# A change to a kernel

A Trainium2 kernel in Tile. Each change is traced through the code before it is run; then its result is given, and at the end why.

## The inputs

From the reference program:

~~~python
kernel_name = 'mk_xattn_ffn_d2_seqx_r4_c2a5bc'
~~~

The reference program's inputs, by name, type and shape:

~~~text
x: float32 [2, 1024, 256]
ctx_768: float32 [2, 77, 192]
mask_BxS2_bk0: bool [2, 77]
L0_xattn_ln_x_g: float32 [192]
L0_xattn_ln_x_b: float32 [192]
L0_xattn_ln_l_g: float32 [256]
L0_xattn_ln_l_b: float32 [256]
L0_xattn_qn_g: float32 [64]
L0_xattn_kn_g: float32 [64]
L0_xattn_Wq: float32 [256, 256]
L0_xattn_Wkv: float32 [512, 192]
L0_xattn_Wlkv: float32 [512, 256]
L0_xattn_Wo: float32 [256, 256]
L0_xattn_bo: float32 [256]
L0_ffn_W1: float32 [1024, 256]
L0_ffn_b1: float32 [1024]
L0_ffn_W2: float32 [256, 1024]
L0_ffn_b2: float32 [256]
L0_ffn_scale: float32 []
L1_xattn_Wq: float32 [256, 512]
L1_xattn_Wk: float32 [192, 512]
L1_xattn_Wv: float32 [192, 512]
L1_xattn_Wo: float32 [512, 256]
L1_xattn_bo: float32 [256]
L1_ffn_router_w: float32 [8, 256]
L1_ffn_w1: float32 [8, 256, 1024]
L1_ffn_b1: float32 [8, 1024]
L1_ffn_w2: float32 [8, 1024, 256]
L1_ffn_b2: float32 [8, 256]
~~~

## The kernel

This version passes the check below. Parts that the changes do not touch are left out, as marked.

~~~python
from contextlib import ExitStack
import concourse.bass as bass
import concourse.tile as tile
from concourse import bass_utils, mybir
from concourse._compat import with_exitstack
F32 = mybir.dt.float32
F32R = mybir.dt.float32r
F16 = mybir.dt.float16
BF16 = mybir.dt.bfloat16
I32 = mybir.dt.int32
U8 = mybir.dt.uint8
AF = mybir.ActivationFunctionType
ALU = mybir.AluOpType
AX = mybir.AxisListType
PSUM = bass.MemoryType.PSUM
DRAM = bass.MemoryType.DRAM
NB = 2
S = 1024
D = 256
NT = 8
NC0 = 78
NK0 = NC0 + S
CQ = 86
CAP = 257
C_LNG, C_LNB, C_QG, C_KG, C_B1F, C_B1M, C_B2M, C_XG, C_XB = 0, 2, 4, 5, 6, 14, 78, 94, 96
NVEC = 98
K_ID, K_VEC, K_TRI, K_BLK, K_IOTA, K_EDG, K_TOK, K_PAD, K_TP1 = 0, 128, 226, 354, 482, 570, 578, 586, 590
NCON = 598
SCH = tuple((128 * c, min(128, 616 - 128 * c)) for c in range(5))
class HL:
    def __init__(self, hi, lo):
        self.hi, self.lo = hi, lo
    def __getitem__(self, k):
        return HL(self.hi[k], self.lo[k])
@with_exitstack
def kernel_body(ctx, tc, x, ctxp, ctxT, mcol, mrow, wqkv, wkv, wo0, w1t, w2t, wq1t, wk1, wv1, wo1,
# ... lines 37 to 39 left out
    V, A, G = nc.vector, nc.scalar, nc.gpsimd
    def pools(stack, side="left"):
        def f(name, bufs, **kw):
            with tc.using_default_side(side):
                return stack.enter_context(tc.tile_pool(name=name, bufs=bufs, reuse_waits="tile", **kw))
        return f
    pool = pools(ctx)
    const = pool("const", 1)
    small = pool("small", 3)
    xp = pool("xp", 1)
    dramp = ctx.enter_context(tc.tile_pool(name="dram", bufs=1, space=DRAM))
    P = {}
    pin = tc.keep_in_program_order
    def psum(stack, **bufs):
        for tag, (w, n) in bufs.items():
            P[tag] = (stack.enter_context(tc.tile_pool(name="ps_" + tag, bufs=n, space=PSUM, reuse_waits="tile")), w)
    def ps(name="ps", tag="ps"):
        p, w = P[tag]
        return p.tile([128, 512] if w == 1 else [128, w, 512], F32, tag=tag, name=name)
    def dump(name, ap):
        if name in dbg:
            nc.sync.dma_start(dbg[name], ap)
    xs = [xp.tile([128, NT, D], F32, name=f"x{b}") for b in range(NB)]
    xv = x.rearrange("(b t p) d -> b p t d", p=128, t=NT)
    nc.sync.dma_start(xs[0][:, 0:4, :], xv[0][:, 0:4, :])
    con = const.tile([128, NCON], F32, name="con")
# ... lines 66 to 68 left out
    rowb = const.tile([128, 3, 256], F32, name="rowb")
    dig = const.tile([128, 8], I32, name="dig")
    scl = const.tile([128, 1], F32, name="scl")
    def split(hi, lo, src, eng=None):
        A.copy(hi, src)
        (eng or V).tensor_tensor(lo, src, hi.bitcast(F32), ALU.subtract)
    def load_hl(p, src, shape, name, rawp, tag=None, eng=None, q=None, rawtag="raw"):
        raw = rawp.tile(shape, F32, name=name + "w", tag=rawtag)
        (q or nc.sync).dma_start(raw, src)
        hi = p.tile(shape, F32R, name=name + "h", tag=(tag or name) + "h")
        G.dma_start(hi, src)
        lo = p.tile(shape, F32R, name=name + "l", tag=(tag or name) + "l")
        (eng or V).tensor_tensor(lo, raw, hi.bitcast(F32), ALU.subtract)
        return HL(hi, lo)
    def mm(o, lhsT, rhs, start=True, stop=True):
        nc.tensor.matmul(o, lhsT=lhsT, rhs=rhs, start=start, stop=stop)
    def mm3(o, a, b, start=True, stop=True):
        mm(o, a.hi, b.hi, start, False)
        mm(o, a.hi, b.lo, False, False)
        mm(o, a.lo, b.hi, False, stop)
    def rsqrt(v, n, p=128, name="rs"):
        t = small.tile([p, n], I32, name=name + "i", tag=f"rsi{n}")
# ... lines 91 to 93 left out
        for i in range(3):
            a = small.tile([p, n], F32, name=name + "a", tag=f"rsa{n}")
            V.tensor_tensor(a, y, y, ALU.mult)
            V.scalar_tensor_tensor(a, a, -0.5, v, ALU.mult, ALU.mult)
            z = small.tile([p, n], F32, name=name + "y", tag=f"rsy{n}")
# ... lines 99 to 101 left out
    def ln_stats(src, n, p=128, twice=False, name="ln"):
        st = small.tile([p, n, 6], F32, name=name + "st", tag=f"lnst{n}")
        mv = small.tile([p, n, 2], F32, name=name + "mv", tag=f"lnmv{n}")
# ... lines 105 to 107 left out
        v = small.tile([p, n], F32, name=name + "v", tag=f"lnv{n}")
# ... lines 109 to 113 left out
        nm = small.tile([p, n], F32, name=name + "nm", tag=f"lnnm{n}")
        V.scalar_tensor_tensor(nm, mv[:, :, 0], -1.0, r, ALU.mult, ALU.mult)
        return mv, r, nm
    def ln_row(dst, src, st, i, eng=None):
        mv, r, nm = st
        if eng is V:
            V.tensor_scalar(dst, src, mv[:, i, 0:1], r[:, i:i + 1], ALU.subtract, ALU.mult)
        else:
            A.activation(dst, src, AF.Identity, bias=nm[:, i:i + 1], scale=r[:, i:i + 1])
    def ln_T(p, X, st, hf, off, name, affine=None, tag="xT", eng=None, bufs=None):
        hi = p.tile([128, 2, 512], F32R, name=name + "h", tag=tag + "h", bufs=bufs)
        lo = p.tile([128, 2, 512], F32R, name=name + "l", tag=tag + "l", bufs=bufs)
        xn = []
        for k in range(4):
            t = p.tile([128, D], F32, name=name + "n", tag="xn", bufs=4)
            ln_row(t, X[:, hf * 4 + k, :], st, hf * 4 + k - off, V if eng == "mix" and k % 2 == 0 else eng)
            xn.append(t)
        for c in range(2):
# ... lines 132 to 136 left out
            else:
                g, bb = affine(c)
                f = p.tile([128, 512], F32, name=name + "f", tag=tag + "f")
# ... lines 140 to 143 left out
    def add_row(b, i):
        for t in range(NT):
            G.tensor_tensor(xs[b][:, t, :], xs[b][:, t, :], rowb[:, i, :], ALU.add)
    sA, sB = ExitStack(), ExitStack()
    poolA, poolB = pools(sA, "right"), pools(sB)
    wp = poolB("w0", 1)
    q0p = poolB("q0", 1)
# ... lines 151 to 154 left out
    ap = poolA("a0", 1)
    s0 = ExitStack()
    cp = pools(s0)("c0", 1)
    kc = wA.tile([128, 2, 4, NC0], F32R, name="kc")
    cv = wA.tile([NC0, 2, 256], F32, name="cv")
    kcp = wA.tile([128, 2, 2, NC0], F32, name="kcp")
    keep = cp.tile([128, 2, NC0], F32, name="keep")
    drop = wA.tile([128, 2, NC0], F32, name="drop")
    W = HL(wA.tile([128, 2, 768], F32R, name="wqkvh"), wA.tile([128, 2, 768], F32R, name="wqkvl"))
    wraw = cp.tile([128, 2, 768], F32, name="wqkvr")
    cx = cp.tile([NC0, 2, 192], F32, name="cx")
    nc.sync.dma_start(cx, ctxp.rearrange("b p d -> p b d"))
    nc.sync.dma_start(wraw, wqkv.rearrange("(c p) n -> p c n", p=128))
    Wcr = cp.tile([96, 2, 512], F32, name="wkvr")
    A.dma_start(Wcr, wkv.rearrange("(c p) n -> p c n", p=96))
    nc.sync.dma_start(xs[0][:, 4:8, :], xv[0][:, 4:8, :])
    mc8 = wp.tile([NC0, 2], U8, name="mc8")
    nc.sync.dma_start(mc8, mcol)
    mr8 = cp.tile([128, 2 * NC0], U8, name="mr8")
    nc.sync.dma_start(mr8, mrow.rearrange("a n -> (a n)").partition_broadcast(128))
    Wor = cp.tile([128, 2, 256], F32, name="wor")
    ones = wp.tile([1, 128], F32, name="ones")
    G.memset(ones, 1.0)
    zerob = wp.tile([1, 260], BF16, name="zerob")
    G.memset(zerob, 0.0)
    qg = wp.tile([128, 1], F32, name="qg")
    mbias = wp.tile([NC0, 2], F32, name="mbias")
    vsc = wp.tile([128, 2], F32, name="vsc")
    def affA(c):
        return vec[:, C_LNG + c:C_LNG + c + 1], vec[:, C_LNB + c:C_LNB + c + 1]
    def lnA(b):
        return [ln_stats(xs[b][:, hf * 4:hf * 4 + 4, :], 4, twice=True, name=f"l0{b}{hf}") for hf in range(2)]
    stA = {0: [ln_stats(xs[0][:, 0:4, :], 4, twice=True, name="l000")]}
    lnc = ln_stats(cx, 2, NC0, name="lnc")
    for c in range(2):
        A.copy(W.hi[:, c, :], wraw[:, c, :])
        G.tensor_tensor(W.lo[:, c, :], wraw[:, c, :], W.hi[:, c, :].bitcast(F32), ALU.subtract)
    Wc = HL(cp.tile([96, 2, 512], F32R, name="wkvh"), cp.tile([96, 2, 512], F32R, name="wkvl"))
    split(Wc.hi, Wc.lo, Wcr, G)
    Wo = HL(wp.tile([128, 2, 256], F32R, name="wo0h"), wp.tile([128, 2, 256], F32R, name="wo0l"))
    def late_loads():
        nc.sync.dma_start(Wor, wo0.rearrange("(c p) n -> p c n", p=128))
        nc.sync.dma_start(rowb, rows.rearrange("a d -> (a d)").partition_broadcast(128))
        nc.sync.dma_start(con[:, K_TRI:NCON], consts[:, K_TRI:NCON])
        nc.sync.dma_start(dig, digits)
        nc.sync.dma_start(scl, scale.partition_broadcast(128))
    def v_scale():
        av = cp.tile([128, 8], F32, name="av")
# ... lines 203 to 205 left out
        gb = cp.tile([128, 2, 2], F32, name="gb")
        V.scalar_tensor_tensor(gb, av2[:, :, 0, :], 16.0, av2[:, :, 1, :], ALU.mult, ALU.add)
        ab = cp.tile([128, 2, 2, 256], F32, name="ab")
# ... lines 209 to 214 left out
        g1 = cp.tile([1, 1], F32, name="g1")
# ... lines 216 to 224 left out
    def rms(qk, n, t, k, p, engs=(G,)):
        ss = small.tile([n, t, k], F32, name="ss", tag=f"ss{t * k}")
        for i in range(t):
            sq = p.tile([128, 512], F32, name="sq", tag="xTf")
            A.activation(sq[0:n, 0:64 * k], qk[:, i, :], AF.Square)
            V.tensor_reduce(ss[:, i, :], sq[0:n, 0:64 * k].rearrange("p (h d) -> p h d", d=64), AX.X, ALU.add)
        V.tensor_scalar(ss, ss, 1.0 / 64, 1e-16, ALU.mult, ALU.max)
        rn = rsqrt(ss.rearrange("p t h -> p (t h)"), t * k, n, name="rn").rearrange("p (t h) -> p t h", h=k)
        for i in range(t):
            v = qk[:, i, :].rearrange("p (h d) -> p h d", d=64)
            engs[i % len(engs)].tensor_tensor(v, v, rn[:, i, :, None].to_broadcast([n, k, 64]), ALU.mult)
    def context():
        st = lnc
        cn = cp.tile([NC0, 2, 192], F32, name="cn")
# ... lines 239 to 245 left out
        xc = HL(cp.tile([96, 2, 2, NC0], F32R, name="xch"), cp.tile([96, 2, 2, NC0], F32R, name="xcl"))
        for c in range(2):
# ... lines 248 to 250 left out
            f = cp.tile([96, 2, NC0], F32, name="xcf", tag="xcf", bufs=2)
# ... lines 252 to 254 left out
        ck = cp.tile([NC0, 2, 256], F32, name="ck")
# ... lines 256 to 271 left out
    Md = [dramp.tile([128, 2, 616], F32, name=f"Md{b}") for b in range(NB)]
    VWd = [dramp.tile([5 * 128, 256], F32, name=f"VWd{b}") for b in range(NB)]
    def prep1():
        s1 = ExitStack()
        p1 = pools(s1)("pr1", 1)
        tags = ["sc"]
        def ps1(name):
            tags.append(tags.pop(0))
            return ps(name=name, tag=tags[-1])
        cT = p1.tile([96, 2, 154], F32, name="cT")
        A.dma_start(cT, ctxT.rearrange("(c p) n -> p c n", p=96))
        wq = p1.tile([128, 4, 256], F32, name="wq")
        A.dma_start(wq, wq1t.rearrange("(h p) n -> p h n", p=128))
        wo = p1.tile([128, 4, 256], F32, name="wo")
        A.dma_start(wo, wo1.rearrange("(h p) n -> p h n", p=128))
        kz = p1.tile([128, 2, 4, 154], F32, name="kz")
        vz = p1.tile([128, 4, 154], F32, name="vz")
        G.memset(kz, 0.0)
        G.memset(vz, 0.0)
        def proj(wd):
            w = p1.tile([96, 2, 512], F32, name="wkv1", tag="wkv1")
            A.dma_start(w, wd.rearrange("(c p) n -> p c n", p=96))
            return w
        def heads_of(w, r, cols):
            p = ps1("pkv")
            for c in range(2):
                mm(p[:, 0:cols.stop - cols.start], w[:, c, r * 128:r * 128 + 128], cT[:, c, cols], c == 0, c == 1)
            return p
# ... lines 300 to 306 left out
        for b in range(NB):
            for c in range(2):
                m = p1.tile([128, 616], F32, name="m1", tag="m1", bufs=1)
# ... lines 310 to 317 left out
        for b in range(NB):
# ... lines 319 to 323 left out
            for r in range(4):
# ... lines 325 to 328 left out
                v = p1.tile([77, 2, 256], F32, name="vw1", tag="vw1", bufs=1)
                A.copy(v, p[0:77, :].rearrange("p (i d) -> p i d", i=2))
                nc.sync.dma_start(VWd[b][r * 154:r * 154 + 154, :].rearrange("(i p) d -> p i d", i=2), v)
        s1.close()
    qkv = {}
    hd = {}
    def heads(p, pr):
        for n, k, w in (("qa", 128, S), ("qb", 65, S), ("ka", 128, NK0), ("kb", 65, NK0)):
            t = hd[n + "2", pr] = p.tile([k, 2, w], F32R, name=f"{n}{pr}")
            for i in range(2):
                hd[n, pr * 2 + i] = t[:, i, :]
        G.dma_start(hd["kb2", pr][64:65, :, :], onesrow)
        for n in ("ks", "kd"):
            hd[n, pr] = p.tile([128, NK0 // 2 + 1], F32R, name=f"{n}{pr}")
    def v_init(b):
        qkv[b] = {}
        vs = (vp if b else wA).tile([128, NT + 1, 4, 129], F16, name=f"vs{b}")
        G.memset(vs[:, :, :, 64:65], 1.0)
        qkv[b]["vs"] = vs
    def v_split(b, t, src, n=128):
        vs = qkv[b]["vs"]
        vv = src.rearrange("p (h d) -> p h d", d=64)
        A.activation(vs[0:n, t, :, 0:64], vv, AF.Copy, scale=vsc[0:n, 0:1])
        V.scalar_tensor_tensor(vs[0:n, t, :, 65:129], vv, vsc[0:n, 0:1], vs[0:n, t, :, 0:64], ALU.mult, ALU.subtract)
    def qkv_steps(b, hf):
        d = qkv[b]
        def first():
            d["xT"] = ln_T(ap, xs[b], stA[b][hf], hf, hf * 4, f"xT{b}", affA, eng="mix" if b == 0 else V)
            d["qk", hf] = ap.tile([128, 4, 512], F32, name=f"qk{b}", tag="qk", bufs=2)
        def tile_(t):
            xT = d["xT"]
            for w, s in ((512, slice(0, 512)), (256, slice(512, 768))):
                p = ps(name="pqkv")
                for c in range(2):
                    mm3(p[:, 0:w], xT[:, c, t * 128:(t + 1) * 128], W[:, c, s], c == 0, c == 1)
                if w == 512:
                    A.copy(d["qk", hf][:, t, :], p)
                else:
                    v_split(b, hf * 4 + t, p[:, 0:256])
        return [first] + [lambda t=t: tile_(t) for t in range(4)] + [lambda: rms(d["qk", hf], 128, 4, 8, ap, (V, G) if b == 0 else (G,))]
    def qk_T(b, hf, pr):
        d = qkv[b]
        qk = d["qk", hf]
        sl = slice(hf * 512, hf * 512 + 512)
        kl = slice(NC0 + hf * 512, NC0 + hf * 512 + 512)
        tq, tk = ps(name="tq"), ps(name="tk")
        for k in range(4):
            nc.tensor.transpose(tq[:, k * 128:(k + 1) * 128], qk[:, k, pr * 128:(pr + 1) * 128], ident)
            nc.tensor.transpose(tk[:, k * 128:(k + 1) * 128], qk[:, k, 256 + pr * 128:256 + (pr + 1) * 128], ident)
        for i in range(2):
            h, q0 = pr * 2 + i, slice(i * 64, i * 64 + 64)
            qa, qb, ka, kb = (hd[n, h] for n in ("qa", "qb", "ka", "kb"))
            A.activation(qa[0:64, sl], tq[q0, :], AF.Copy, scale=qg[q0, :])
            V.scalar_tensor_tensor(qb[0:64, sl], tq[q0, :], qg[q0, :], qa[0:64, sl].bitcast(F32), ALU.mult, ALU.subtract)
            A.copy(ka[0:64, kl], tk[q0, :])
            V.tensor_tensor(ka[64:128, kl], tk[q0, :], ka[0:64, kl].bitcast(F32), ALU.subtract)
        ks, kd = hd["ks", pr], hd["kd", pr]
        at = slice(NC0 // 2 + hf * 256, NC0 // 2 + hf * 256 + 256)
        k2 = bp.tile([128, 256], F32, name="k2", tag="k2")
        A.copy(k2, tk[:, 256:512])
        V.tensor_tensor(ks[:, at], tk[:, 0:256], k2, ALU.add)
        V.tensor_tensor(kd[:, at], tk[:, 0:256], k2, ALU.subtract)
        if hf == 0:
            k0 = small.tile([128, 1], F32, name="k0")
            A.copy(k0, tk[:, 0:1])
            c2 = bp.tile([128, NC0], F32, name="c2", tag="c2", bufs=1)
            V.scalar_tensor_tensor(c2, drop[:, b, :], k0, kcp[:, b, pr, :], ALU.mult, ALU.add)
            m = NC0 // 2
            G.tensor_tensor(ks[:, 0:m], c2[:, 0:m], c2[:, m:NC0], ALU.add)
            G.tensor_tensor(kd[:, 0:m], c2[:, 0:m], c2[:, m:NC0], ALU.subtract)
        qa, ka, kb = (hd[n + "2", pr] for n in ("qa", "ka", "kb"))
        G.dma_start(qa[64:128, :, sl], qa[0:64, :, sl])
        G.dma_start(kb[0:64, :, kl], ka[0:64, :, kl])
        if hf == 0:
            c = kc[:, b, pr * 2:pr * 2 + 2, :].bitcast(F32)
            G.tensor_copy(ka[:, :, 0:NC0], c)
            G.tensor_copy(kb[0:64, :, 0:NC0], c[0:64])
    def qmax(b, h, t, run=(0, 1)):
        d = qkv[b]
        if t % 4 == 0 and run[0] == 0:
            d["mx"] = bp.tile([128, 4, 2], F32, name=f"mx{b}", tag="mx")
        mx, qa = d["mx"], hd["qa", h]
        half = slice(h % 2 * 64, h % 2 * 64 + 64)
        for k in run:
# ... lines 413 to 417 left out
            ab = bp.tile([128, 276], F32, name="mab", tag="mab")
            A.activation(ab, pd[:, 0:276], AF.Abs)
            jk = bp.tile([128, 276], BF16, name="mjk", tag="mjk", bufs=1)
            V.tensor_tensor_reduce(jk, pe[:, 0:276], ab, 1.0, -3e38, ALU.add, ALU.max, mx[:, t % 4, k:k + 1])
        if t % 4 == 3 and run[-1] == 1:
            m4 = bp.tile([128, 4], F32, name="m4", tag="m4")
# ... lines 424 to 426 left out
            ms = bp.tile([4, 128], F32R, name="ms", tag="ms")
            A.activation(ms, pt[0:4, 0:128], AF.Copy, bias=6.9375, scale=-0.5)
            G.dma_start(hd["qb", h][64:65, (t - 3) * 128:(t + 1) * 128], ms)
    def scores(b, h, hf, j):
# ... lines 431 to 434 left out
        p = ps(name="sc", tag="sc")
        mm(p[0:n], ka[:, kk], qa[:, sl], True, False)
        mm(p[0:n], kb[:, kk], qb[:, sl], False, True)
        bias = 0.0 if j < NT else mbias[:, b:b + 1]
        p32 = pp.tile([128, 512], F32, name="p32", tag="p32")
        lo = pp.tile([128, 512], F16, name="plo", tag="plo")
# ... lines 441 to 444 left out
    def weigh(b, h, hf, j):
        d = qkv[b]
        vs, (hi, lo) = d["vs"], d["pt", h, hf, j]
        n = 128 if j < NT else NC0
        if j == 0:
            av = d["av"] = ps(name="av", tag="av")
            mm(av[:, 0:260], zerob[:, 0:128], zerob[:, 0:260], True, False)
        av = d["av"]
        for k in range(4):
            q1 = slice(k * 128, k * 128 + 128)
            mm(av[:, k * 65:k * 65 + 65], hi[0:n, q1], vs[0:n, j, h, 0:65], False, False)
            mm(av[:, k * 65:k * 65 + 64], hi[0:n, q1], vs[0:n, j, h, 65:129], False, False)
            mm(av[:, k * 65:k * 65 + 65], lo[0:n, q1], vs[0:n, j, h, 0:65], False, j == NT and k == 3)
        if j == NT:
            if h == 0 and hf == 0:
                d["o"] = vp.tile([128, NT, D], F32, name=f"o{b}", tag="o")
            a3 = av[:, 0:260].rearrange("p (k d) -> p k d", d=65)
            rc = small.tile([128, 4], F32, name="rc")
            V.reciprocal(rc, a3[:, :, 64])
            V.tensor_scalar(rc, rc, vsc[:, 1:2], None, ALU.mult)
            V.tensor_tensor(d["o"][:, hf * 4:hf * 4 + 4, h * 64:h * 64 + 64], a3[:, :, 0:64],
                            rc[:, :, None].to_broadcast([128, 4, 64]), ALU.mult)
    def proj0(b, hf):
        o = qkv[b]["o"]
        hi = vp.tile([128, 2, 512], F32R, name="oTh", tag="oTh")
        lo = vp.tile([128, 2, 512], F32R, name="oTl", tag="oTl")
        for c in range(2):
            t = ps(name="tpo")
            for k in range(4):
                nc.tensor.transpose(t[:, k * 128:(k + 1) * 128], o[:, hf * 4 + k, c * 128:(c + 1) * 128], ident)
            split(hi[:, c, :], lo[:, c, :], t)
        oT = HL(hi, lo)
        for k in range(4):
            t = hf * 4 + k
            p = ps(name="po")
            for c in range(2):
                mm3(p[:, 0:256], oT[:, c, k * 128:(k + 1) * 128], Wo[:, c, :], c == 0, c == 1)
            V.tensor_tensor(xs[b][:, t, :], p[:, 0:256], xs[b][:, t, :], ALU.add)
        if hf == 1:
            dump(f"att0{b}", o)
            dump(f"x1{b}", xs[b])
    v_init(0)
    q00 = qkv_steps(0, 0)
    q00[0]()
    context()
    late_loads()
    v_scale()
    for f in q00[1:]:
        f()
    split(Wo.hi, Wo.lo, Wor, G)
    stA[0].append(ln_stats(xs[0][:, 4:8, :], 4, twice=True, name="l001"))
    heads(q0p, 0)
    v_split(0, NT, cv[:, 0, :], NC0)
    for f in qkv_steps(0, 1):
        f()
    qk_T(0, 0, 0)
    qk_T(0, 1, 0)
    V.tensor_copy(xs[1][:, 0, 0:1], qkv[0]["qk", 1][:, 0, 0:1])
    nc.sync.dma_start(xs[1], xv[1])
    for t in range(4):
        qmax(0, 0, t)
    with tc.high_priority(offset=-600):
        prep1()
    s0.close()
    vp = poolB("v0", 1)
    q1p = poolB("q1", 1)
    units = [(b, h, hf) for b in range(NB) for h in range(4) for hf in range(2)]
    tasks = {u: [] for u in units}
    def maxima(u, v):
        b, h, hf = v
        tasks[u] += [lambda t=t, k=k: qmax(b, h, t, (k,)) for t in range(hf * 4, hf * 4 + 4) for k in range(2)]
    def pair1():
        heads(q1p, 1)
        qk_T(0, 0, 1)
    maxima(units[0], units[1])
    tasks[units[1]] += [pair1, lambda: qk_T(0, 1, 1)]
    for i in range(2, len(units)):
        maxima(units[i - 2], units[i])
    def more(u, *fs):
        a = tasks[u]
        n = len(a) + len(fs)
        r, i, k = [], 0, 0
        for m in range(n):
            if k * n <= m * len(fs) and k < len(fs):
                r.append(fs[k])
                k += 1
            else:
                r.append(a[i])
                i += 1
        tasks[u] = r
    def lnA1():
        v_init(1)
        v_split(1, NT, cv[:, 1, :], NC0)
        stA[1] = lnA(1)
    def later(b, hf):
        st = []
        def get(i):
            if not st:
                st.extend(qkv_steps(b, hf))
            st[i]()
        return [lambda i=i: get(i) for i in range(6)]
    ffn = {}
    sF, sR = ExitStack(), ExitStack()
    def next_of(g):
        return lambda: next(g)
    def ffn_start(b):
        if b == 0:
            rp = ffn["rp"] = pools(sR, "right")("r1", 1)
            wf = pools(sR, "right")("f0", 1)
            w1r = rp.tile([128, 2, 1024], F32, name="w1r")
            pin(nc.sync.dma_start(w1r, w1t.rearrange("(c p) n -> p c n", p=128)))
            w2r = rp.tile([128, 8, 256], F32, name="w2r")
            pin(nc.sync.dma_start(w2r, w2t.rearrange("(c p) n -> p c n", p=128)))
            ffn["raw"] = w1r, w2r
        else:
            rp, wf = ffn["rp"], ffn["wf"]
        w1r, w2r = ffn["raw"]
        st = ln_stats(xs[b], NT, name=f"f0{b}")
        ffn[b] = d = {"st": st}
        yield
        x0 = rp.tile([128, D], F32, name="x0", tag="x0")
        ln_row(x0, xs[b][:, 0, :], st, 0)
        od = rp.tile([128, 2, 8], F32, name=f"od{b}", tag="od")
        p = ps(name="pod")
        for c in range(2):
            nc.tensor.transpose(p[:, c * 128:c * 128 + 128], x0[:, c * 128:(c + 1) * 128], ident)
        V.tensor_scalar(od, p[:, 0:256].rearrange("p (c t) -> p c t", c=2)[:, :, 2:18:2], scl, None, ALU.mult)
        def even(g):
            ev = rp.tile([128, 4, 256], F32, name=f"ev{b}", tag="ev")
            for k in range(2):
                p = ps(name="pe")
                for i in range(2):
                    tk = 1 + 2 * (g * 4 + k * 2 + i)
                    mm(p[:, i * 256:i * 256 + 256], ident[:, tk:tk + 1].to_broadcast([128, 128]), x0)
                A.copy(ev[:, k * 2:k * 2 + 2, :], p.rearrange("p (i d) -> p i d", i=2))
            return ev
        W1 = HL(wf.tile([128, 2, 1024], F32R, name=f"w1h{b}"), wf.tile([128, 2, 1024], F32R, name=f"w1l{b}"))
        W2 = HL(wf.tile([128, 8, 256], F32R, name=f"w2h{b}"), wf.tile([128, 8, 256], F32R, name=f"w2l{b}"))
        d["W"] = W1, W2
        ev = even(0)
        yield
        for c in range(2):
            we = rp.tile([128, 1024], F32, name="we", tag="we")
            for i in range(4):
                s = slice(i * 256, i * 256 + 256)
                V.scalar_tensor_tensor(we[:, s], ev[:, i, :], od[:, c, i:i + 1], w1r[:, c, s], ALU.mult, ALU.add)
            split(W1.hi[:, c, :], W1.lo[:, c, :], we, G)
            yield
        ev = even(1)
        yield
        for c in range(2):
            we = rp.tile([128, 4, 256], F32, name="we", tag="we")
            for i in range(4):
                s = slice(i * 64, i * 64 + 64)
                V.scalar_tensor_tensor(we[:, :, s], ev[:, i, :].rearrange("p (r q) -> p q r", q=4),
                                       od[:, c, 4 + i:5 + i], w2r[:, c::2, s], ALU.mult, ALU.add)
            split(W2.hi[:, c::2, :], W2.lo[:, c::2, :], we, G)
            yield
    def ffn_h(b, hf, j):
        d = ffn[b]
        if j == 0:
            d["xT"] = ln_T(fp, xs[b], d["st"], hf, 0, f"fT{b}")
        xT, W1 = d["xT"], d["W"][0]
        p = ps(name="ph", tag="ph")
        for c in range(2):
            mm3(p, W1[:, c, j * 128:(j + 1) * 128], xT[:, c, :], c == 0, c == 1)
        bias = vec[:, C_B1F + j:C_B1F + j + 1]
        h = HL(hp.tile([128, 512], F32R, name="hh", tag="hh"), hp.tile([128, 512], F32R, name="hl", tag="hl"))
        g32 = fp.tile([128, 512], F32, name="g32", tag="g32")
        A.activation(h.hi, p, AF.Gelu, bias=bias)
        A.activation(g32, p, AF.Gelu, bias=bias)
        V.tensor_tensor(h.lo, g32, h.hi.bitcast(F32), ALU.subtract)
        d["h", hf, j] = h
    def ffn_o(b, hf, j):
        d = ffn[b]
        W2, h = d["W"][1], d["h", hf, j]
        for k in range(4):
            if j == 0:
                d["po", k] = ps(name="po", tag="po")
            mm3(d["po", k][:, 0:256], h[:, k * 128:(k + 1) * 128], W2[:, j, :], j == 0, j == 7)
            if j == 7:
                t = hf * 4 + k
                V.tensor_tensor(xs[b][:, t, :], d["po", k][:, 0:256], xs[b][:, t, :], ALU.add)
        if j == 7 and hf == 1:
            add_row(b, 1)
            dump(f"x2{b}", xs[b])
    a0, a1 = later(1, 0), later(1, 1)
    more((0, 0, 1), lnA1, *a0[0:2], lambda: add_row(0, 0))
    more((0, 1, 0), *a0[2:6])
    more((0, 1, 1), *a1[0:3])
    more((0, 2, 0), *a1[3:6])
    more((0, 2, 1), lambda: qk_T(1, 0, 0), lambda: qk_T(1, 1, 0))
    more((1, 0, 0), lambda: qk_T(1, 0, 1), lambda: qk_T(1, 1, 1), sA.close)
    more((1, 0, 1), lambda: proj0(0, 0), lambda: proj0(0, 1))
    fw = ffn_start(0)
    more((1, 1, 0), next_of(fw), lambda: add_row(1, 0))
    more((1, 1, 1), next_of(fw), next_of(fw))
    more((1, 2, 0), next_of(fw), next_of(fw))
    more((1, 2, 1), next_of(fw), next_of(fw))
    more((1, 3, 1), lambda: proj0(1, 0))
    steps = [(u, j) for u in units for j in range(NT + 1)]
    LAG = 2
    for i in range(len(steps) + LAG):
        if i < len(steps):
            u, j = steps[i]
            scores(*u, j)
            ts = tasks[u]
            for k in range(len(ts) * j // (NT + 1), len(ts) * (j + 1) // (NT + 1)):
                ts[k]()
        if i >= LAG:
            u, j = steps[i - LAG]
            weigh(*u, j)
    proj0(1, 1)
    sB.close()
    tabs = [dramp.tile([S, 264], F32, name=f"tab{b}") for b in range(NB)]
    ixs = [const.tile([CQ, 8, 4], I32, name=f"ix{b}") for b in range(NB)]
    ix2s = [const.tile([CQ, 8, 4], I32, name=f"iy{b}") for b in range(NB)]
    Ms, VWs, L1 = [], [], {}
    def l1_weights():
        rawr = fp.tile([128, 2, 8], F32, name="rwr")
        pin(nc.sync.dma_start(rawr, rwt.rearrange("(c p) n -> p c n", p=128)))
        rw = L1["rw"] = HL(xc.tile([128, 2, 8], F32R, name="rwh"), xc.tile([128, 2, 8], F32R, name="rwl"))
        pin(A.copy(rw.hi, rawr))
        V.tensor_tensor(rw.lo, rawr, rw.hi.bitcast(F32), ALU.subtract)
        for b in range(NB):
            raw = fp.tile([128, 2, 616], F32, name=f"M{b}r", tag="Mr")
            pin(nc.sync.dma_start(raw, Md[b]))
            hi = wp2.tile([128, 2, 616], F32R, name=f"M{b}h")
            lo = wp2.tile([128, 2, 616], F32R, name=f"M{b}l")
            pin(A.copy(hi, raw))
            pin(V.tensor_tensor(lo, raw, hi.bitcast(F32), ALU.subtract))
            Ms.append(HL(hi, lo))
        for b in range(NB):
            hi = wp2.tile([128, 5, 256], F32R, name=f"VW{b}h")
            lo = wp2.tile([128, 5, 256], F32R, name=f"VW{b}l")
            raw = fp.tile([128, 5, 256], F32, name=f"VW{b}r", tag="Mr")
            for o, n, c in ((0, 128, slice(0, 4)), (512, 104, slice(4, 5))):
                pin(nc.sync.dma_start(raw[0:n, c, :], VWd[b][o:o + (c.stop - c.start) * n, :].rearrange("(c p) d -> p c d", p=n)))
                pin(A.copy(hi[0:n, c, :], raw[0:n, c, :]))
                pin(V.tensor_tensor(lo[0:n, c, :], raw[0:n, c, :], hi[0:n, c, :].bitcast(F32), ALU.subtract))
            VWs.append(HL(hi, lo))
        for n, k in (("blk", K_BLK), ("tri", K_TRI)):
            L1[n] = xc.tile([128, 128], BF16, name=n)
            V.tensor_copy(L1[n], con[:, k:k + 128])
        L1["onb"] = xc.tile([128, 128], BF16, name="onb")
        V.memset(L1["onb"], 1.0)
        L1["onf"] = xc.tile([128, 128], F32, name="onf")
        V.memset(L1["onf"], 1.0)
        L1["iota"] = xc.tile([128, CQ], F16, name="iota")
        V.tensor_copy(L1["iota"], con[:, K_IOTA:K_IOTA + CQ])
    x1 = {}
    def x1_scores(b, t):
        d, M = x1[b], Ms[b]
        xT, k4 = d["xT", t // 4], t % 4
        pe = xt.tile([128, 8, 77], F32, name="pe", tag="pe", bufs=LAGX + 1)
        s8 = small.tile([128, 8], F32, name="s8")
        for g in range(2):
            p = ps(tag="pw", name="ps1")
            for c in range(2):
                mm3(p[:, 0:308], xT[:, c, k4 * 128:(k4 + 1) * 128], M[:, c, g * 308:g * 308 + 308], c == 0, c == 1)
            v = p[:, 0:308].rearrange("p (h k) -> p h k", h=4)
            m4 = small.tile([128, 4], F32, name="m4")
            V.tensor_reduce(m4, v, AX.X, ALU.max)
            V.tensor_scalar(m4, m4, -1.0, None, ALU.mult)
            for i in range(4):
                h = g * 4 + i
                A.activation(pe[:, h, :], v[:, i, :], AF.Exp, bias=m4[:, i:i + 1], accum_out=s8[:, h:h + 1])
        V.reciprocal(s8, s8)
        G.tensor_tensor(pe, pe, s8[:, :, None].to_broadcast([128, 8, 77]), ALU.mult)
        d["pe", t] = pe
    def x1_out(b, t):
        d, X, VW = x1[b], xs[b], VWs[b]
        pf = d["pe", t].rearrange("p h k -> p (h k)")
        pT = HL(xt.tile([128, 5, 128], F32R, name="pTh", tag="pTh", bufs=2), xt.tile([128, 5, 128], F32R, name="pTl", tag="pTl", bufs=2))
        q = ps(tag="pq", name="pt1")
        o = ps(name="po2", tag="po")
        for c, (r0, n) in enumerate(SCH):
            nc.tensor.transpose((q[0:n, c * 128:c * 128 + 128] if c < 4 else o[0:n, 256:384]), pf[:, r0:r0 + n], ident)
        split(pT.hi[:, 0:4, :], pT.lo[:, 0:4, :], q.rearrange("p (c k) -> p c k", c=4))
        split(pT.hi[0:104, 4, :], pT.lo[0:104, 4, :], o[0:104, 256:384])
        for c, (r0, n) in enumerate(SCH):
            mm3(o[:, 0:256], pT[0:n, c, :], VW[0:n, c, :], c == 0, c == 4)
        V.tensor_tensor(X[:, t, :], o[:, 0:256], X[:, t, :], ALU.add)
        if t % 2 == 1:
            route_tiles(b, t // 2)
    def x1_start(b):
        st = ln_stats(xs[b], NT, name=f"x1{b}")
        x1[b] = {("xT", hf): ln_T(xt, xs[b], st, hf, 0, f"gT{b}", tag=f"xT{hf}", bufs=1) for hf in range(2)}
        add_row(b, 2)
    rt = {}
    def route_tiles(b, g):
        X = xs[b]
        if g == 0:
            rt[b] = (xa.tile([128, NT, 264], F32, name=f"rn{b}", tag="rn"), xa.tile([128, S], F32, name=f"srep{b}", tag="srep"))
        xn, srep = rt[b]
        st = ln_stats(X[:, 2 * g:2 * g + 2, :], 2, name=f"r{b}")
        for i in range(2):
            ln_row(xn[:, 2 * g + i, 0:256], X[:, 2 * g + i, :], st, i, V if i else None)
        xT = HL(xa.tile([128, 2, 256], F32R, name="rTh", tag="rTh"), xa.tile([128, 2, 256], F32R, name="rTl", tag="rTl"))
        p = ps(name="tpr")
        for c in range(2):
            for k in range(2):
                nc.tensor.transpose(p[:, (c * 2 + k) * 128:(c * 2 + k + 1) * 128], xn[:, g * 2 + k, c * 128:(c + 1) * 128], ident)
        split(xT.hi, xT.lo, p.rearrange("p (c k) -> p c k", c=2))
        pl = ps(name="pl")
        for c in range(2):
            mm3(pl[0:8, 0:256], L1["rw"][:, c, :], xT[:, c, :], c == 0, c == 1)
        A.copy(srep[0:8, g * 256:g * 256 + 256], pl[0:8, 0:256])
    def route(b):
        dump(f"x3{b}", xs[b])
        nc.sync.dma_start(out[b * S:(b + 1) * S, :].rearrange("(t p) d -> p t d", p=128), xs[b])
        xn, srep = rt[b]
        lT = srep[0:8, :]
        plog = ps(name="plog")
        for t in range(8):
            nc.tensor.transpose(plog[:, t * 8:t * 8 + 8], lT[:, t * 128:(t + 1) * 128], ident[0:8, 0:8])
        lg = plog[:, 0:64].rearrange("p (t e) -> p t e", e=8)
        m8 = small.tile([128, 8], F32, name="rm8")
        V.tensor_reduce(m8, lg, AX.X, ALU.max)
        sc = xa.tile([128, 8, 8], F32, name=f"sc{b}", tag="sc")
        V.tensor_tensor(sc, lg, m8[:, :, None].to_broadcast([128, 8, 8]), ALU.subtract)
        A.activation(sc, sc, AF.Exp)
        V.tensor_reduce(m8, sc, AX.X, ALU.add)
        V.reciprocal(m8, m8)
        V.tensor_tensor(sc, sc, m8[:, :, None].to_broadcast([128, 8, 8]), ALU.mult)
        V.tensor_copy(xn[:, :, 256:264], sc)
        nc.sync.dma_start(tabs[b].rearrange("(t p) d -> p t d", p=128), xn)
        dump(f"sc{b}", sc)
        yield
        yield from select(b, sc, srep)
    def select(b, sc, srep):
        def t8(name, dt=F32, bufs=1):
            return xa.tile([128, 8, 8], dt, name=f"{name}{b}", tag=name, bufs=bufs)
        s16 = xa.tile([128, 8, 8, 16], F32, name=f"s16{b}", tag="s16", bufs=1)
        V.tensor_copy(s16, sc[:, :, :, None].to_broadcast([128, 8, 8, 16]))
        for hf in range(2):
            p = ps(name="prep")
            for k in range(4):
                mm(p[:, k * 128:(k + 1) * 128], s16[:, hf * 4 + k].rearrange("p e k -> p (e k)"), ident)
            A.copy(srep[:, hf * 512:hf * 512 + 512], p)
        yield
        cur = xa.tile([128, 1], I32, name=f"cur{b}", tag="cur")
        V.memset(cur, 0)
        cand = xa.tile([128, 1], I32, name=f"cand{b}", tag="cand")
        V.tensor_copy(cand, dig[:, 0:1])
        cd = xa.tile([128, 1], I32, name=f"cd{b}", tag="cd")
        cnt = xa.tile([128, 1], F32, name=f"cnt{b}", tag="cnt")
        flag = xa.tile([128, 1], BF16, name=f"flag{b}", tag="flag")
        dg = xa.tile([128, 1], I32, name=f"dg{b}", tag="dg")
        junk = s16.rearrange("p t e k -> p (t e k)")
        for i in range(8):
            shift = 28 - 4 * i
            V.tensor_scalar(junk, srep, cand.bitcast(F32), None, ALU.is_ge, ALU.add, accum_out=cnt)
            V.tensor_scalar(flag, cnt, float(CAP), None, ALU.is_ge)
            p = ps(name="pdig")
            mm(p[:, 0:1], L1["blk"], flag)
            if i < 7:
                V.tensor_tensor(cd, cur, dig[:, i + 1:i + 2], ALU.bitwise_or)
            V.tensor_scalar(dg, p[:, 0:1], float(1 << shift), None, ALU.mult)
            if i < 7:
                V.tensor_tensor(cand, cd, dg, ALU.bitwise_or)
            V.tensor_tensor(cur, cur, dg, ALU.bitwise_or)
            yield
        th = xa.tile([128, 8], F32, name=f"th{b}", tag="th")
        V.tensor_scalar(th, con[:, K_EDG:K_EDG + 8], cur.bitcast(F32), None, ALU.mult)
        pth = ps(name="pth")
        mm(pth[:, 0:8], L1["onf"], th)
        thb = xa.tile([128, 8], F32, name=f"thb{b}", tag="thb")
        V.tensor_copy(thb, pth[:, 0:8])
        thr = thb[:, None, :].to_broadcast([128, 8, 8])
        yield
        onb, iota = L1["onb"], L1["iota"]
        ge = xa.tile([128, 2, 8, 8], BF16, name=f"ge{b}", tag="ge")
        V.tensor_tensor(ge[:, 0], sc, thr, ALU.is_gt)
        V.tensor_tensor(ge[:, 1], sc, thr, ALU.is_equal)
        pcu, ptt = ps(name="pcu"), ps(name="ptt")
        for i in range(2):
            mm(pcu[:, i * 64:i * 64 + 64], L1["tri"], ge[:, i].rearrange("p t e -> p (t e)"), True, False)
            for k in range(7):
                mm(pcu[:, i * 64 + (k + 1) * 8:i * 64 + 64], onb,
                   ge[:, i, k:k + 1, :].to_broadcast([128, 7 - k, 8]), False, k == 6)
        for k in range(8):
            mm(ptt[:, 0:8], onb, ge[:, 0, k, :], k == 0, k == 7)
        cu = xa.tile([128, 2, 8, 8], F32, name=f"cu{b}", tag="cu")
        V.tensor_copy(cu, pcu[:, 0:128].rearrange("p (i t e) -> p i t e", i=2, t=8))
        need = xa.tile([128, 8], F32, name=f"need{b}", tag="need")
        V.tensor_scalar(need, ptt[:, 0:8], -1.0, float(CAP), ALU.mult, ALU.add)
        nb_ = need[:, None, :].to_broadcast([128, 8, 8])
        sel, pos, emp, us = t8("sel"), t8("pos"), t8("emp"), t8("us")
        V.tensor_tensor(sel, cu[:, 1], nb_, ALU.is_le)
        V.tensor_tensor(sel, sel, ge[:, 1], ALU.mult)
        V.tensor_tensor(sel, sel, ge[:, 0], ALU.add)
        V.tensor_tensor(pos, cu[:, 1], nb_, ALU.min)
# ... lines 838 to 852 left out
        ort = xa.tile([128, 8, 8, 4], F16, name=f"ort{b}", tag="ort")
# ... lines 854 to 859 left out
        for e in range(8):
            oq = xa.tile([128, 8, CQ], F16, name=f"oq{b}", tag="oq", bufs=2)
# ... lines 862 to 872 left out
    def load_expert(e, p):
        raws, hl = [], []
        for i, src in enumerate((w1[e].rearrange("(c p) n -> p c n", p=128), w2[e].rearrange("(c p) n -> p c n", p=128))):
            n = 1024 if i == 0 else 256
            hi = p.tile([128, 2048 // n, n], F32R, name=f"e{i}{e}h", tag=f"e{i}h")
            lo = p.tile([128, 2048 // n, n], F32R, name=f"e{i}{e}l", tag=f"e{i}l")
            hl.append(HL(hi, lo))
            m = 1024 // n
            for k in range(2):
                raw = er.tile([128, m, n], F32, name="er", tag="er")
# ... lines 883 to 892 left out
    def expert_x(e, b):
        ix = ixs[b]
        g = ea.tile([CQ, 3, 264], F32, name="g", tag="g", bufs=3)
        for k in range(3):
            G.indirect_dma_start(
                out=g[:, k, :], out_offset=None, in_=tabs[b][:, :],
                in_offset=bass.IndirectOffsetOnAxis(ap=ix[:, e, k:k + 1], axis=0),
                bounds_check=S - 1, oob_is_err=True)
        gt = ea.tile([CQ, 3], F32, name="gt", tag="gt", bufs=4)
        V.tensor_tensor(gt, g[:, :, 256 + e], con[0:CQ, K_PAD:K_PAD + 3], ALU.mult)
        xT = HL(ea.tile([128, 2, 258], F32R, name="xeh", tag="xeh"), ea.tile([128, 2, 258], F32R, name="xel", tag="xel"))
        for c in range(2):
            p = ps(name="pxe", tag="pt")
            for k in range(3):
                nc.tensor.transpose(p[:, k * CQ:(k + 1) * CQ], g[:, k, c * 128:(c + 1) * 128], ident[0:CQ, 0:CQ])
            split(xT.hi[:, c, :], xT.lo[:, c, :], p[:, 0:258])
        ex[e, b] = dict(xT=xT, gt=gt)
    def expert_h(e, b, j):
        d = ex[e, b]
        W1, xT = ews[e][0], d["xT"]
        p = ps(name="phe", tag="phe")
        for c in range(2):
            mm3(p[:, 0:258], W1[:, c, j * 128:(j + 1) * 128], xT[:, c, :], c == 0, c == 1)
        bias = vec[:, C_B1M + e * 8 + j:C_B1M + e * 8 + j + 1]
        h = HL(ea.tile([128, 258], F32R, name="heh", tag="heh", bufs=4), ea.tile([128, 258], F32R, name="hel", tag="hel", bufs=4))
        g32 = ea.tile([128, 258], F32, name="ge32", tag="ge32", bufs=3)
        A.activation(h.hi, p[:, 0:258], AF.Gelu, bias=bias)
        A.activation(g32, p[:, 0:258], AF.Gelu, bias=bias)
        V.tensor_tensor(h.lo, g32, h.hi.bitcast(F32), ALU.subtract)
        d["h", j] = h
    def expert_y(e, b, j):
        d = ex[e, b]
        W2, h = ews[e][1], d["h", j]
        for c in range(2):
            if j == 0:
                d["py", c] = ps(name="py", tag="py")
            mm3(d["py", c][:, 0:258], W2[:, j, c * 128:(c + 1) * 128], h, j == 0, j == 7)
        if j < 7:
            return
        yT = ea.tile([128, 2, 258], F32, name="yT", tag="yT")
        for c in range(2):
            A.activation(yT[:, c, :], d["py", c][:, 0:258], AF.Identity, bias=vec[:, C_B2M + e * 2 + c:C_B2M + e * 2 + c + 1])
        ye = ea.tile([CQ, 3, 256], F32, name="ye", tag="ye")
        for k in range(3):
            p = ps(name="pyt", tag="pt")
            for c in range(2):
                nc.tensor.transpose(p[0:CQ, c * 128:(c + 1) * 128], yT[:, c, k * CQ:(k + 1) * CQ], ident)
            A.activation(ye[:, k, :], p[0:CQ, 0:256], AF.Copy, scale=d["gt"][:, k:k + 1])
            G.indirect_dma_start(
                out=out[:, :], out_offset=bass.IndirectOffsetOnAxis(ap=ix2s[b][:, e, k:k + 1], axis=0),
                in_=ye[:, k, :], in_offset=None, bounds_check=NB * S - 1, oob_is_err=True, compute_op=ALU.add)
    poolF = pools(sF)
    ffn["wf"] = poolF("fw1", 1)
    fp = poolF("f1", 2)
    hp = poolF("h1", 4)
    psum(sF, ph=(1, 2), po=(1, 4), ps=(1, 2))
    sX, sE = ExitStack(), ExitStack()
    steps = [(b, hf, j) for b in range(NB) for hf in range(2) for j in range(8)]
    fw = ffn_start(1)
    for i in range(len(steps) + LAG):
        if i in (1, 3, 5, 6, 8, 10, 11, 12):
            next(fw, None)
        if i < len(steps):
            ffn_h(*steps[i])
        if i >= LAG:
            ffn_o(*steps[i - LAG])
            if i - LAG == 15:
                sR.close()
                poolX = pools(sX, "right")
                xc = pools(ctx, "right")("xc", 1)
                xt = poolX("xt", 3)
                wp2 = poolX("w2", 1)
                l1_weights()
            if i - LAG == 24:
                x1_start(0)
    sF.close()
    psum(sE, ps=(1, 2))
    psum(sX, pw=(1, 3), pq=(1, 1), po=(1, 2))
    poolE = pools(ctx)
    xa = poolE("xa", 1)
    ew = poolE("ew", 2)
    er = poolE("er", 2)
    ld = {e: load_expert(e, ew) for e in range(2)}
    LAGX, NSEL = 2, 3
    steps = [(b, t) for b in range(NB) for t in range(NT)]
    for i in range(len(steps) + LAGX):
        if i < len(steps):
            if i == NT - 2:
                x1_start(1)
            x1_scores(*steps[i])
        for e, at in ((0, (1, 5, 5, 6, 6)), (1, (7, 11, 11, 12, 12))):
            for k in range(at.count(i)):
                next(ld[e])
        if i >= LAGX:
            x1_out(*steps[i - LAGX])
            if i - LAGX == NT - 1:
                sel = route(0)
            if i - LAGX >= NT - 1:
                for k in range(NSEL):
                    next(sel, None)
    for _ in sel:
        pass
    sX.close()
    psum(sE, phe=(1, 2), py=(1, 2), pt=(1, 2))
    poolY = pools(ctx)
    ew2 = poolY("ew2", 1)
    ea = poolY("ea", 2)
    ld[2] = load_expert(2, ew2)
    next(ld[2])
    sel = route(1)
    next(sel)
    order = [(e, b) for b in range(NB) for e in range(3)] + [(e, b) for e in range(3, 8) for b in range(NB)]
    steps = [(e, b, j) for e, b in order for j in range(8)]
    for i in range(len(steps) + LAG):
        if i < len(steps):
            e, b, j = steps[i]
            if (e, b) == (0, 1) and j == 0:
                for _ in sel:
                    pass
            if j == 0:
                expert_x(e, b)
            if e == 0 and b == 0 and 3 <= j < 7:
                next(ld[2])
            n = {(1, 1): 3, (2, 1): 4, (3, 0): 5, (4, 0): 6, (5, 0): 7}.get((e, b))
            if j == (7 if n == 4 or n == 5 else 0) and n:
                ld[n] = load_expert(n, ew2 if n % 3 == 2 else ew)
                next(ld[n])
            n = {(2, 1): 3, (3, 0): 4, (3, 1): 5, (4, 1): 6, (5, 1): 7}.get((e, b))
            if n and j >= 4:
                next(ld[n])
            next(sel, None)
            expert_h(e, b, j)
        if i >= LAG:
            expert_y(*steps[i - LAG])
    sE.close()
def _host(inputs):
    import numpy as np
    f = {k: np.asarray(v) for k, v in inputs.items()}
    t = lambda n: np.ascontiguousarray(f[n].T)
    ctx = f["ctx_768"]
    ctxp = np.zeros((NB, NC0, 192), np.float32)
    ctxp[:, :77] = ctx
    mask = np.zeros((NB, NC0), bool)
    mask[:, :77] = f["mask_BxS2_bk0"]
    vecs = np.zeros((128, NVEC), np.float32)
    def put(c, v, p=128):
        v = np.asarray(v).reshape(-1, p).T
        vecs[:p, c:c + v.shape[1]] = v
    put(C_LNG, f["L0_xattn_ln_l_g"])
    put(C_LNB, f["L0_xattn_ln_l_b"])
    put(C_QG, np.concatenate([f["L0_xattn_qn_g"]] * 2))
    put(C_KG, np.concatenate([f["L0_xattn_kn_g"]] * 2))
    put(C_B1F, f["L0_ffn_b1"])
    put(C_B1M, f["L1_ffn_b1"])
    put(C_B2M, f["L1_ffn_b2"])
    put(C_XG, f["L0_xattn_ln_x_g"], 96)
    put(C_XB, f["L0_xattn_ln_x_b"], 96)
    p = np.arange(128)
    con = np.zeros((128, NCON), np.float32)
    con[:, K_ID:K_ID + 128] = np.eye(128)
    con[:, K_VEC:K_VEC + NVEC] = vecs
    con[:, K_TRI:K_TRI + 128] = p[:, None] <= p[None, :]
    con[:, K_BLK:K_BLK + 128] = (p[:, None] // 16 == p[None, :] // 16) & (p[:, None] % 16 > 0)
    con[:, K_IOTA:K_IOTA + CQ] = 1 + np.arange(CQ)[None, :]
    con[:, K_EDG:K_EDG + 8] = p[:, None] == 16 * np.arange(8)[None, :]
    con[:, K_TOK:K_TOK + 8] = p[:, None] + 128 * np.arange(8)[None, :]
    con[:, K_TP1:K_TP1 + 8] = p[:, None] + 128 * np.arange(8)[None, :] + 1
    con[:, K_PAD:K_PAD + 3] = 1
    con[CQ - 1, K_PAD + 2] = 0
    digits = ((p[:, None] % 16) << (28 - 4 * np.arange(8))[None, :])
    digits[:, 0] = np.where(p % 16 < 4, (p % 16) << 28, 0x7F000000)
    digits = digits.astype(np.int32)
    return dict(
        x=f["x"].reshape(NB * S, D), ctxp=ctxp, ctxT=np.ascontiguousarray(ctx.reshape(NB * 77, 192).T),
        mcol=np.ascontiguousarray(mask.T), mrow=mask.reshape(1, -1),
        wqkv=np.concatenate([t("L0_xattn_Wq"), t("L0_xattn_Wlkv")], axis=1), wkv=t("L0_xattn_Wkv"), wo0=t("L0_xattn_Wo"),
        w1t=t("L0_ffn_W1"), w2t=t("L0_ffn_W2"), wq1t=t("L1_xattn_Wq"), wk1=f["L1_xattn_Wk"], wv1=f["L1_xattn_Wv"],
        wo1=f["L1_xattn_Wo"], rwt=t("L1_ffn_router_w"), w1=f["L1_ffn_w1"], w2=f["L1_ffn_w2"],
        rows=np.stack([f["L0_xattn_bo"], f["L0_ffn_b2"], f["L1_xattn_bo"]]), scale=f["L0_ffn_scale"].reshape(1),
        consts=con, digits=digits, onesrow=np.ones((1, 2, NK0), np.float32))
def kernel(**inputs):
    import numpy as np
    import concourse.bacc as bacc
    from concourse.bass_utils import run_bass_kernel_spmd
    nc = bacc.Bacc("TRN2", target_bir_lowering=False, num_devices=1)
    arrays, args = {}, {}
    for name, a in _host(inputs).items():
        a = np.ascontiguousarray(a)
        arrays[f"in_{name}"] = a
        args[name] = nc.dram_tensor(f"in_{name}", a.shape, mybir.dt.from_np(a.dtype), kind="ExternalInput").ap()
    o = nc.dram_tensor("out_0", (NB * S, D), F32, kind="ExternalOutput").ap()
    with tile.TileContext(nc, schedule_with_timeline_sim=True) as tc:
        kernel_body(tc, out=o, **args)
    r = run_bass_kernel_spmd(nc, [arrays], core_ids=[0])
    return np.asarray(r.results[0]["out_0"]).reshape(NB, S, D)
~~~

## The check

Each version is built for the chip and then run in the instruction-level simulator with its race detector on. The run must end, and the outputs must be finite and agree with the reference within bounds. A version can fail by a data race, a semaphore race, a deadlock, NaN or inf, wrong values, a read of memory that it has not written, or a refusal by the build. The simulator fills memory that was never written with NaN and refuses most reads of bytes that still belong to an earlier tile. Tile gives a tile its slot at its first write; tiles of one tag take their slots in the order in which the code first writes them, while other ready work may be reordered; a deadlock over slots is found when the kernel is built.

## Change 1, to the kernel above

~~~diff
--- before.py
+++ after.py
@@ -634,8 +634,7 @@
     more((0, 1, 1), *a1[0:3])
     more((0, 2, 0), *a1[3:6])
     more((0, 2, 1), lambda: qk_T(1, 0, 0), lambda: qk_T(1, 1, 0))
-    more((1, 0, 0), lambda: qk_T(1, 0, 1), lambda: qk_T(1, 1, 1), sA.close)
-    more((1, 0, 1), lambda: proj0(0, 0), lambda: proj0(0, 1))
+    more((1, 0, 0), lambda: qk_T(1, 0, 1), lambda: qk_T(1, 1, 1), lambda: proj0(0, 0), lambda: proj0(0, 1), sA.close)
     fw = ffn_start(0)
     more((1, 1, 0), next_of(fw), lambda: add_row(1, 0))
     more((1, 1, 1), next_of(fw), next_of(fw))
@@ -644,6 +643,8 @@
     more((1, 3, 1), lambda: proj0(1, 0))
     steps = [(u, j) for u in units for j in range(NT + 1)]
     LAG = 2
+    ms_ = ctx.enter_context(ExitStack())
+    ms_.enter_context(tc.manual_schedule(engines={mybir.EngineType.PE,mybir.EngineType.Activation,mybir.EngineType.DVE,mybir.EngineType.Pool}))
     for i in range(len(steps) + LAG):
         if i < len(steps):
             u, j = steps[i]
@@ -654,6 +655,7 @@
         if i >= LAG:
             u, j = steps[i - LAG]
             weigh(*u, j)
+    ms_.close()
     proj0(1, 1)
     sB.close()
     tabs = [dramp.tile([S, 264], F32, name=f"tab{b}") for b in range(NB)]
@@ -1081,7 +1083,7 @@
         arrays[f"in_{name}"] = a
         args[name] = nc.dram_tensor(f"in_{name}", a.shape, mybir.dt.from_np(a.dtype), kind="ExternalInput").ap()
     o = nc.dram_tensor("out_0", (NB * S, D), F32, kind="ExternalOutput").ap()
-    with tile.TileContext(nc, schedule_with_timeline_sim=True) as tc:
+    with tile.TileContext(nc) as tc:
         kernel_body(tc, out=o, **args)
     r = run_bass_kernel_spmd(nc, [arrays], core_ids=[0])
     return np.asarray(r.results[0]["out_0"]).reshape(NB, S, D)
~~~

### Trace

1. Hunks in order.
 - Hunk one moves `proj0(0, 0)` and `proj0(0, 1)` from unit (1,0,1) into unit (1,0,0), ahead of `sA.close`. It touches tags `o`, `oTh`, `oTl`, PSUM tag `ps`, and `xs[0]`.
 - Hunk two opens `tc.manual_schedule` over PE, Activation, DVE and Pool before the attention loop.
 - Hunk three closes it before `proj0(1, 1)`.
 - Hunk four drops `schedule_with_timeline_sim=True`. No shape, bank or index changes.

2. Place of the moved tasks. `maxima(units[8], units[10])` gives (1,0,0) eight tasks; five extras make 13. `more` puts extras where `k*13 <= m*5`: m = 0, 3, 6, 8, 11. The loop runs `13*j//9` to `13*(j+1)//9`: j=0 runs m0, j=1 m1, j=2 m2-3, j=3 m4, j=4 m5-6, j=5 m7, j=6 m8-9, j=7 m10, j=8 m11-12. So `proj0(0,0)` falls at j=4, `proj0(0,1)` at j=6, `sA.close` at j=8.

3. Does `proj0(0,1)` read `o` before it is written? Its last columns come from `weigh(0,3,1,8)`. With `LAG = 2` that call is traced at the end of (1,0,0) j=1. j=6 is later, so all four heads of rows 4..7 are present; `proj0(0,0)` needs (0,3,0), earlier still.

4. Does fixed order block on tag `o`? `vp = poolB("v0", 1)` gives one slot. The b=1 tile is first written in `weigh(1,0,0,8)`, traced in (1,0,1) at j=1. In the old placement the tasks of (1,0,1) were 10, with extras at m=0 and m=5; m=5 runs at j=5, since `10*5//9` is 5. `proj0(0,1)` would then come after the write that needs its release: a cycle under program order. The new place ends all readers of o0 in (1,0,0) j=6. The move closes this.

5. Is anything in the right-side pools used after `sA.close`? `vs0` in `wA` is last read at (1,0,0) j=1. `qk_T(1,0,1)` and `qk_T(1,1,1)`, which read `kc`, `kcp`, `drop` and `qk`, run at m0 and m3. `proj0` uses `vp`, `Wo` from `wp` and `ident`. The close at j=8 follows all; `ffn_start(0)` opens its pools in (1,1,0).

6. Other tags whose older tile could be held by a later instruction. `qk` has two slots: in (0,0,1) the list of 14 has extras at m = 0, 4, 7, 11, so `pair1` and `qk_T(0,1,1)` sit at m1 and m2, before `a0[1]` at m7 writes a b=1 tile. Closed. `xTh` has one slot: the hf=0 steps end in (0,1,0), and hf=1 starts in (0,1,1). `xn` has four slots for four tiles per call. `mx` groups follow one another.

7. Tag `rsy4`: `lnA(1)` makes two statistics before the first is consumed. If `r` is the last `z`, one tile is held while the second call turns over its own. With three slots, z3 stays live, and z5 plus z6 take the other two once z4 is read. Slots come from a free pool, so there is room. The final lines of `rsqrt` and part of `ln_stats` are left out; no conflict is shown.

8. PSUM. `av` at (b,h,hf) j=0 follows the j=8 evacuation by `V.tensor_tensor`, traced earlier. `qk_T` holds `tq` and `tk`; `proj0` holds one `ps` tile at a time, evacuated by `split` or the add. `proj0(1,0)` is the sole task of (1,3,1), run at j=8, after `weigh(1,3,0,8)` at j=1.

9. Probability tiles: `scores` at step i is traced before `weigh` at i-2, so three must be live. The `pp` pool and part of `scores` are left out. Two slots would cycle under fixed order; nothing printed shows the count. This stays an open risk.

10. FFN pieces in the region: `ev`, `we` and `x0` are each consumed before their next write (`even(0)` use ends before `even(1)`). The pinned DMAs run on SP, outside the listed engines. Other waits still come from the tile access history, so fixed order adds no race.

11. Values: `xs[0]` receives `add_row(0,0)` in (0,0,1), then both projections, then `ffn_start(0)` statistics in (1,1,0). Only position changed. `prep1` precedes the region and its `sc` tiles are first written ahead of the scores. Later phases without the timeline simulation still trace acyclically: `pe` has `LAGX + 1` slots, `hh` four, `heh` four.

12. Forecast: a pass. The riskiest access is the b=1 first write of `o` in the single slot of `v0`, closed by `lambda: proj0(0, 1)` now in (1,0,0). The residual risk is a slot deadlock through the unseen `pp` count.

Verdict before the run: it passes the check (chance of passing: 73 in 100).

### Result

The version passed the check.

## Why change 1 passed

A near version deadlocked:

~~~text
DeadlockException: Deadlock detected!
Tile av_3876 (needed by I-3877, InstMatmult from kernel.py::84) is waiting for a slot of tag 'av' (without tag= or offset=, a tile's tag is its name) of pool 'ps_av' (bufs=1); all of that tag's slots are held by av_3552.
Tile o1_3856 (needed by I-3860, InstTensorTensor from kernel.py::465) is waiting for a slot of tag 'o' of pool 'v0' (bufs=1); all of that tag's slots are held by o0_1418.
If the tiles on a line above must be live at the same time, raise bufs= for their tag or give some of them another tag.
  line 1087, in kernel: with tile.TileContext(nc, schedule_with_timeline_sim=True) as tc:
~~~

From that version to this one:

~~~diff
--- before.py
+++ after.py
@@ -635,6 +635,5 @@
     more((0, 2, 0), *a1[3:6])
     more((0, 2, 1), lambda: qk_T(1, 0, 0), lambda: qk_T(1, 1, 0))
-    more((1, 0, 0), lambda: qk_T(1, 0, 1), lambda: qk_T(1, 1, 1), sA.close)
-    more((1, 0, 1), lambda: proj0(0, 0), lambda: proj0(0, 1))
+    more((1, 0, 0), lambda: qk_T(1, 0, 1), lambda: qk_T(1, 1, 1), lambda: proj0(0, 0), lambda: proj0(0, 1), sA.close)
     fw = ffn_start(0)
     more((1, 1, 0), next_of(fw), lambda: add_row(1, 0))
@@ -646,5 +645,5 @@
     LAG = 2
     ms_ = ctx.enter_context(ExitStack())
-    ms_.enter_context(tc.manual_schedule(engines={mybir.EngineType.PE,mybir.EngineType.Activation}))
+    ms_.enter_context(tc.manual_schedule(engines={mybir.EngineType.PE,mybir.EngineType.Activation,mybir.EngineType.DVE,mybir.EngineType.Pool}))
     for i in range(len(steps) + LAG):
         if i < len(steps):
@@ -1085,5 +1084,5 @@
         args[name] = nc.dram_tensor(f"in_{name}", a.shape, mybir.dt.from_np(a.dtype), kind="ExternalInput").ap()
     o = nc.dram_tensor("out_0", (NB * S, D), F32, kind="ExternalOutput").ap()
-    with tile.TileContext(nc, schedule_with_timeline_sim=True) as tc:
+    with tile.TileContext(nc) as tc:
         kernel_body(tc, out=o, **args)
     r = run_bass_kernel_spmd(nc, [arrays], core_ids=[0])
~~~

The easiest break is tag `o` of pool `v0`, built by `poolB("v0", 1)`: o1 can be written only after every reader of o0. Its first write is the `V.tensor_tensor` in `weigh(1,0,0,8)`, traced in unit (1,0,1) at j=1. The last reader of o0 is `proj0(0, 1)`, through PE transposes.

The near version kept that call in (1,0,1), as m=5 of 10 tasks, at j=5. At j=2 `weigh(1,0,1,0)` asks for a new `av`. The message shows both halves: I-3860 waits for o0_1418, and I-3877 waits for av_3552, which that same tensor_tensor must read before it is released. With PE held in program order, the transposes that would free o0 stand behind I-3877, which closes the cycle. The message prints the two slots; the third link comes from the code.

Here `lambda: proj0(0, 1)` is m=8 of 13 in (1,0,0), at j=6, so all readers of o0 precede both requests. The rule is that a single slot's last reader must not stand, on an engine kept in order, behind work that waits for the next first write.

In the kernel before the change the old placement stood safely because, with no `manual_schedule`, the transposes could likely be scheduled ahead of that matmul. Moving the calls without the other hunks is not run.

On a chip. No chip run of this version is shown, and a pass in the simulator leaves that open.

The trace in hindsight. The forecast was right, and step 4 decided it: it found the old cycle at j=5 and the move that removes it. Its counts hold on recount: 13 tasks, extras at m = 0, 3, 6, 8, 11, and projections at j=4 and j=6.



Step 7 rested on left-out parts of `rsqrt` and `ln_stats`, step 5 on the left-out definition of `wA`, and step 11 on the left-out parts of `prep1`. Step 9 left the `pp` slot count open. The pass settles that none of these makes this version fail, but it does not reveal the count.

To carry over. When a region of a Tile kernel is put under `manual_schedule`, check for each single-slot tag that the old tile's last reader is traced before the new tile's first write, and before any later request on the reader's engine that depends on that write.
